# A change to a kernel

A Trainium2 kernel in Tile. Each change is traced through the code before it is run; then its result is given, and at the end why.

## The kernel

This version passes the check below. Parts that the changes do not touch are left out, as marked.

~~~python
from contextlib import ExitStack
import numpy as np
import concourse.bass as bass
import concourse.tile as tile
from concourse import mybir
from concourse._compat import with_exitstack
F32 = mybir.dt.float32
I32 = mybir.dt.int32
AF = mybir.ActivationFunctionType
ALU = mybir.AluOpType
AX = mybir.AxisListType
PSUM = bass.MemoryType.PSUM
P = 128
C = 256
H = W = 32
N = H * W
NJ = 64
KS = 6
E = 8
Q = 256
EPS = 1e-5
SLOTS = 256
TILES = (2 * N + E * (SLOTS - 1)) // SLOTS
_PAR = [
    ("wq", 256), ("wk", 256), ("wv", 256), ("wo", 512), ("w2", 128), ("z3", 47),
    ("dw", 36), ("dwb", 1), ("pw", 4), ("w1x", 1), ("w1y", 1), ("cb1", 1), ("cb2", 1), ("cb3", 1),
    ("bo", 2), ("rw", 64),
]
_CST = [
    ("ident", 128), ("gavg", 128), ("base", 512), ("basef", 128),
    ("gq", 1), ("cx", 1), ("cy", 8), ("rev", 64),
    ("ones", 128), ("before", 128), ("full", 256), ("tiles", (E - 1) * TILES), ("form", 12),
]
def _columns(spec):
    at, out = 0, {}
    for name, n in spec:
        out[name] = slice(at, at + n)
        at += n
    return out, at
PAR, NPAR = _columns(_PAR)
CST, NCST = _columns(_CST)
STEPS = 128
TURNS = STEPS // 2
def second_form(b, table, n):
    return n % 2 == 1
def in_order(tc, free):
    last, loose = {}, {}
    def after(ins, before):
        tc.add_manual_dep(
            ins, before.name,
            mybir.DependencyInfo(mybir.DependencyClass.NoSync, mybir.DependencyReason.DATA),
            reason="in order",
        )
    for ins in tc.nc.cur_bb.bb.instructions:
        before, others = last.get(ins.engine), loose.setdefault(ins.engine, [])
        if before is not None and (ins.name in free or not others):
            after(ins, before)
        if ins.name in free:
            others.append(ins)
        else:
            for other in others:
                after(ins, other)
# ... lines 63 to 65 left out
def tile_conv_attn_hybrid(ctx: ExitStack, tc: tile.TileContext, x, par, qw, w1, w2_, cst, out):
    nc = tc.nc
    NB = x.shape[0]
    cpool = ctx.enter_context(tc.tile_pool(name="const", bufs=1))
    one = ctx.enter_context(tc.tile_pool(name="one", bufs=1))
    small = ctx.enter_context(tc.tile_pool(name="small", bufs=2))
    t8 = ctx.enter_context(tc.tile_pool(name="t8", bufs=7))
    t2 = ctx.enter_context(tc.tile_pool(name="t2", bufs=11))
    hpool = ctx.enter_context(tc.tile_pool(name="h", bufs=1))
    wpool = ctx.enter_context(tc.tile_pool(name="w", bufs=3))
    abpool = ctx.enter_context(tc.tile_pool(name="ab", bufs=2))
    dram = ctx.enter_context(tc.tile_pool(name="dram", bufs=3, space=bass.MemoryType.DRAM))
    ps_s = ctx.enter_context(tc.tile_pool(name="ps_s", bufs=1, space=PSUM))
    ps_h = ctx.enter_context(tc.tile_pool(name="ps_h", bufs=2, space=PSUM))
    ps_a = ctx.enter_context(tc.tile_pool(name="ps_a", bufs=1, space=PSUM))
    ps_m = ctx.enter_context(tc.tile_pool(name="ps_m", bufs=2, space=PSUM))
    def big(name):
        return t8.tile([P, 2, N], F32, tag="t8", name=name)
    def low(name, shape=(P, 2, Q)):
        return t2.tile(list(shape), F32, tag="t2", name=name)
    def psum(name):
        return ps_m.tile([P, 512], F32, tag="ps", name=name)
    def tokens(name):
        return big(name).rearrange("p a (m d) -> p (a m) d", d=C)
    def acc(name):
        return ps_a.tile([P, 512], F32, tag="acc", name=name)
    attending = sorting = False
    def aside(name):
        return psum(name) if attending else acc(name)
    def xin(b):
        return x[b].rearrange("(k p) h w -> p k (h w)", p=P)
    xb0 = big("xb")
    nc.sync.dma_start(out=xb0, in_=xin(0))
    cs = cpool.tile([P, NCST], F32, name="cs")
    nc.scalar.dma_start(out=cs, in_=cst)
    pr_ = cpool.tile([P, NPAR], F32, name="pr_")
    nc.scalar.dma_start(out=pr_, in_=par)
    qwt = cpool.tile([P, 2, C], F32, name="qwt")
    nc.sync.dma_start(out=qwt, in_=qw.rearrange("(k p) e -> p k e", p=P))
    def par_(name):
        return pr_[:, PAR[name]]
    def cst_(name):
        return cs[:, CST[name]]
    ident = cst_("ident")
# ... lines 110 to 114 left out
    base = cst_("base")
    rev = cst_("rev")
    pw = par_("pw")
    pwf = cpool.tile([P, 4, 32], F32, name="pwf")
    nc.vector.tensor_copy(pwf, pw.unsqueeze(2).to_broadcast([P, 4, 32]))
    frames = [cpool.tile([P, 36, 2, W + 2], F32, name=f"qp{n}") for n in range(2)]
    for qp in frames:
        nc.gpsimd.memset(qp, 0.0)
    c3s = [cpool.tile([P, 2, 2, 16], F32, name=f"c3{n}") for n in range(2)]
    for c3 in c3s:
        nc.gpsimd.memset(c3, 0.0)
    kvd = cpool.tile([P, 2, P], F32, name="kvd")
    nc.gpsimd.memset(kvd, 0.0)
    ncb2 = cpool.tile([P, 1], F32, name="ncb2")
    nc.vector.tensor_scalar(ncb2, par_("cb2"), -1.0, None, ALU.mult)
    lin_ = cpool.tile([P, 2], F32, name="lin_")
    lp = psum("lin")
    nc.tensor.matmul(lp[:, 0:1], lhsT=par_("w2"), rhs=par_("w1y"), start=True, stop=True)
    nc.vector.tensor_copy(lin_[:, 0:1], lp[:, 0:1])
    nc.vector.tensor_copy(lin_[:, 1:2], par_("cb2"))
    lp = psum("lin")
    nc.tensor.matmul(
        lp[:, 0:2], lhsT=par_("z3")[:, 15:16].to_broadcast([P, P]), rhs=lin_, start=True, stop=True
    )
    lin = cpool.tile([P, 2, 12], F32, name="lin")
    nc.vector.tensor_scalar(lin[:, 0], cst_("form"), lp[:, 0:1], None, ALU.mult)
    nc.vector.tensor_scalar(lin[:, 1], cst_("form"), lp[:, 1:2], par_("cb3"), ALU.mult, ALU.add)
    def inside(qp, k, h):
        return qp.rearrange("p (f r) k x -> p r f k x", f=4)[:, 4 * h : 4 * h + 4, :, k, 1 : W + 1]
    def halves(h):
        return slice(h * 512, (h + 1) * 512)
    def quarter(q):
        return slice(q * Q, (q + 1) * Q)
    def run(steps):
        for _ in steps:
            pass
    xss = [nc.dram_tensor(f"xs{n}", [TILES * SLOTS, C], F32, kind="Internal").ap() for n in range(2)]
    power = cpool.tile([P, 8], F32, name="power")
    nc.vector.memset(power, -0.5)
    sents = set()
    zero = low("zero", (P, C))
    nc.vector.memset(zero, 0.0)
    run0, run1, run2 = (cpool.tile([P, 14, E], F32, name=f"run{n}") for n in range(3))
    for r in (run0, run1, run2):
        nc.vector.memset(r, 0.0)
    chosen = run0[:, 5:14]
    ends = cpool.tile([P, 9], F32, name="ends")
    nc.vector.memset(ends, 0.0)
    def prep(b, xb, st):
        qp = frames[b % 2]
        stats = small.tile([P, 2, 2, 6], F32, name="stats")
        mv = small.tile([P, 2, 2], F32, name="mv")
# ... lines 167 to 172 left out
        nc.tensor.matmul(gm[:, 0:2], lhsT=cst_("gavg"), rhs=mv[:, :, 0], start=True, stop=True)
        gmean = small.tile([P, 2], F32, name="gmean")
        nc.vector.tensor_copy(gmean, gm[:, 0:2])
        dm = small.tile([P, 2], F32, name="dm")
# ... lines 177 to 181 left out
        nc.tensor.matmul(gv[:, 0:2], lhsT=cst_("gavg"), rhs=dm, start=True, stop=True)
        grs = small.tile([P, 2], F32, name="grs")
# ... lines 184 to 188 left out
        for k in range(2):
            nc.vector.tensor_scalar(
                xn[:, k, :], xb[:, k, :], gmean[:, k : k + 1], grs[:, k : k + 1], ALU.subtract, ALU.mult
            )
            yield
        for k in range(2):
            for h in range(2):
                qs = (aside if h else psum)("qs")
                nc.tensor.matmul(qs, lhsT=wq[:, k, :], rhs=xn[:, k, halves(h)], start=True, stop=True)
                nc.scalar.copy(inside(qp, k, h), qs.rearrange("p (r f x) -> p r f x", f=4, x=W))
            yield
        oc = one.tile([P, 16, 8], F32, name="oc")
        dw = par_("dw")
        for t in range(KS * KS):
# ... lines 203 to 205 left out
            if t == 0:
                nc.vector.tensor_scalar(oc, tap, dw[:, 0:1], par_("dwb"), ALU.mult, ALU.add)
            else:
                nc.vector.scalar_tensor_tensor(oc, tap, dw[:, t : t + 1], oc, ALU.mult, ALU.add)
            if t % 3 == 2:
                yield
        oa = one.tile([P, 2, NJ], F32, name="oa")
        nc.scalar.activation(
            oa.rearrange("p k (y x) -> p k y x", x=8), oc.rearrange("p (y k) x -> p k y x", k=2), AF.Gelu
        )
        yield
        op = aside("op")
        for g in range(2):
            for c in range(2):
                nc.tensor.matmul(
                    op.rearrange("p (c k g j) -> p c k g j", c=2, k=2, g=2)[:, c, :, g, :],
                    lhsT=pw[:, 2 * g + c : 2 * g + c + 1].to_broadcast([P, P]), rhs=oa, start=True, stop=True,
                )
        opf = psum("opf")
        nc.tensor.matmul(
            opf[:, 0:128].rearrange("p (k j) -> p k j", k=2),
            lhsT=pwf.rearrange("p a x -> p (a x)"), rhs=oa, start=True, stop=True,
        )
        gk = one.tile([P, 640], F32, name="gk")
        nc.scalar.activation(gk[:, 0:512], op, AF.Tanh)
        nc.scalar.activation(gk[:, 512:640], opf[:, 0:128], AF.Tanh)
        yield
        nc.vector.scalar_tensor_tensor(gk[:, 0:512], gk[:, 0:512], 4.0, base, ALU.mult, ALU.add)
        nc.vector.scalar_tensor_tensor(gk[:, 512:640], gk[:, 512:640], 4.0, cst_("basef"), ALU.mult, ALU.add)
        nc.vector.tensor_scalar(gk, gk, 2.0 / 7.0, -1.0, ALU.mult, ALU.add)
        ft = one.tile([P, 2 * NJ], F32, name="ft")
        nc.vector.tensor_scalar(ft, gk[:, 512:640], -1.0, cst_("gq"), ALU.mult, ALU.add)
        yield
        fl = one.tile([P, 2 * NJ], F32, name="fl")
        nc.scalar.activation(fl, ft, AF.Abs)
        nc.scalar.activation(fl, fl, AF.Ln, bias=1.0)
        yield
        nc.vector.tensor_scalar(ft, ft, 0.0, 2.0, ALU.is_ge, ALU.mult)
        nc.vector.scalar_tensor_tensor(ft, ft, -1.0, fl, ALU.add, ALU.mult)
        yield
        fp = aside("fp")
        nc.tensor.transpose(fp[:, 0:128], ft, ident)
        fr = one.tile([P, 2, 64], F32, name="fr")
        fpv = fp[:, 0:128].rearrange("p (g c x) -> p c g x", g=2, c=2)
        nc.vector.tensor_copy(fr[:, 0].rearrange("p (g x) -> p g x", g=2), fpv[:, 0])
        nc.vector.tensor_copy(
            fr[:, 1].rearrange("p (h g y) -> p h g y", h=2, g=2),
            fpv[:, 1].rearrange("p g (h y) -> p h g y", h=2),
        )
        fd = dram.tile([2, NJ, P], F32, name="fd")
        nc.sync.dma_start(out=fd.rearrange("k j f -> (k j) f"), in_=fr.rearrange("p c f -> p (c f)"))
        st["fd"] = fd
        c3 = c3s[b % 2]
        fdv = fd.rearrange("k (m q) (x h g y) -> q g m k h x y", q=4, x=2, h=2, g=2)
        for q in (2, 3):
            for g in range(2):
                r0 = 32 * q + 16 * g
                for k in range(2):
                    nc.sync.dma_start(out=c3[r0 : r0 + 16, k], in_=fdv[q, g, :, k, :, 1, :])
        yield
        nc.vector.tensor_scalar(gk[:, 0:512], gk[:, 0:512], 1.0, 16.0, ALU.add, ALU.mult)
        yield
        hx = one.tile([P, 256], F32, name="hx")
        nc.scalar.activation(hx, gk[:, 0:256], AF.Abs, bias=cst_("cx"))
        nc.scalar.activation(hx, hx, AF.Relu, bias=1.0, scale=-1.0)
        wt = big("wt")
        wt = wt.rearrange("p a (t f) -> p (a t) f", f=256)
        xt = big("xt")
        xt = xt.rearrange("p a (t k c) -> p (a t) k c", k=2, c=P)
        cy = cst_("cy")
        yield
        for t in range(0, 10, 2):
            if t:
                w2_ = wt[:, t - 2 : t, :]
                nc.gpsimd.tensor_tensor(w2_, w2_, hx.unsqueeze(1).to_broadcast([P, 2, 256]), ALU.mult)
            if t < 8:
                tp = aside("tp")
                tpv = tp.rearrange("p (t k c) -> p t k c", k=2, c=P)
                for u in range(2):
                    for k in range(2):
                        nc.tensor.transpose(tpv[:, u, k, :], xn[:, k, (t + u) * P : (t + u + 1) * P], ident)
                nc.scalar.copy(xt[:, t : t + 2], tpv)
                for u in (t, t + 1):
# ... lines 289 to 316 left out
        kd = small.tile([P, 2, P], F32, name="kd")
        nc.vector.tensor_scalar(kd, kp[:, 0:256].rearrange("p (k j) -> p k j", k=2), 0.125, None, ALU.mult)
        vt = small.tile([P, 2, P], F32, name="vt")
# ... lines 320 to 326 left out
    def terms(b, k, h, part):
        number = 4 * k + 2 * h + part
        fd = sts[b]["fd"].rearrange("k (s r) f -> k r s f", r=2)
        ta = abpool.tile([P, 16, 2, 32], F32, name="ta")
        nb = abpool.tile([P, 16, 2, 16], F32, name="nb")
        nc_ = abpool.tile([P, 2, 8, 16], F32, name="nc")
# ... lines 333 to 339 left out
        def scale():
            nc.scalar.activation(taf, taf, AF.Identity, bias=par_("cb1"), scale=par_("w1x"))
            nc.vector.tensor_scalar(nbf, nbf, par_("w1y"), -1.0, ALU.mult, ALU.mult)
        def second():
            cps = [psum("cp") for _ in range(2)]
            for r, g in ((0, 0), (1, 1), (0, 1), (1, 0)):
                rs, gs = slice(64 * r, 64 * r + 64), slice(64 * g, 64 * g + 64)
                nc.tensor.matmul(
                    cps[r][gs, 0:128], lhsT=par_("w2")[rs, gs], rhs=nb[rs, 1::2, g, :],
                    start=True, stop=True, tile_position=(64 * r, 64 * g),
                )
            for r in range(2):
                nc.scalar.activation(
                    nc_[:, r].rearrange("p s y -> p (s y)"), cps[r][:, 0:128], AF.Identity, bias=ncb2,
                )
        return (ta, nb, nc_, b, number), scale, second
    def first_layer(terms_, n):
        ta, nb, nc_, of, number = terms_
        h1 = hpool.tile([P, 2, 16, W], F32, name="h1", bufs=6)
        a = ta[:, n].unsqueeze(2).to_broadcast([P, 2, 16, W])
        b = nb[:, n].unsqueeze(3).to_broadcast([P, 2, 16, W])
        if second_form(of, number, n):
            nc.vector.tensor_tensor(h1, a, b, ALU.max)
            return h1, nc_[:, :, n // 2]
        nc.gpsimd.tensor_tensor(h1, a, b, ALU.subtract)
        return h1, None
    def rectify(h1, nc_):
        if nc_ is None:
            nc.scalar.activation(h1, h1, AF.Relu)
    def second_layer(h1, nc_):
        h2p = ps_h.tile([P, 2, 512], F32, tag="h2p", name="h2p")
# ... lines 371 to 376 left out
        h2 = hpool.tile([P, 2, 512], F32, name="h2", bufs=6)
# ... lines 378 to 385 left out
    def third_layer(st, k, h, part, h2s):
        if part == 0:
            st["sim"] = ps_s.tile([P, 512], F32, tag="sim", name="sim")
# ... lines 389 to 409 left out
    def softmax(st, k, h, ss, o, bank):
        ex = low("ex", (P, 4, 128))
        def each_head(src, op, name):
            part = small.tile([P, 32], F32, name=name + "p")
            nc.vector.tensor_reduce(part, src.rearrange("p c (j m) -> p (c j) m", m=16), AX.X, op)
            head = small.tile([P, 8], F32, name=name)
            nc.vector.tensor_reduce(
                head.rearrange("p (c g) -> p c g", g=2),
                part.rearrange("p (c q g) -> p c g q", q=4, g=2), AX.X, op,
            )
            return head
        def combine(src, head, op):
            for c in range(4):
                nc.vector.tensor_tensor(
                    ex[:, c].rearrange("p (q g m) -> p q g m", q=4, g=2),
                    src[:, c].rearrange("p (q g m) -> p q g m", q=4, g=2),
                    head[:, 2 * c : 2 * c + 2].unsqueeze(1).unsqueeze(3).to_broadcast([P, 4, 2, 16]), op,
                )
        def turn(src, name):
            tp = bank(name)
            for i in range(4):
                nc.tensor.transpose(tp[:, i * P : (i + 1) * P], src[:, i * P : (i + 1) * P], ident)
            return tp
# ... lines 433 to 441 left out
        at = low("at", (P, 512))
# ... lines 443 to 448 left out
    def statistics(src, mv):
        s6 = small.tile([P, 6], F32, name="ls6")
        nc.vector.bn_stats(s6, src)
        nc.vector.bn_aggr(mv, s6)
    def factors(mv, n):
        rs = small.tile([P, n], F32, name="lrs")
        nc.vector.tensor_scalar(rs, mv[:, :, 1], EPS, None, ALU.add)
        sh = small.tile([P, n], F32, name="lsh")
        nc.vector.tensor_scalar(sh, mv[:, :, 0], -1.0, None, ALU.mult)
        yield
        nc.gpsimd.tensor_tensor(rs, rs, power[:, 0:n], ALU.pow)
        nc.gpsimd.tensor_tensor(sh, sh, rs, ALU.mult)
        yield
        return rs, sh
    def normalize(src, dst, m0, by):
        rs, sh = by
        for m in range(rs.shape[1]):
            nc.scalar.activation(
                dst[:, m0 + m, :], src[:, m0 + m, :], AF.Identity, bias=sh[:, m : m + 1], scale=rs[:, m : m + 1]
            )
    def attention(b, st, o, rt):
# ... lines 470 to 472 left out
        def residual_bias(h):
            for k in range(2):
                xh = x[:, k, halves(h)]
                nc.scalar.activation(xh, xh, AF.Identity, bias=par_("bo")[:, k : k + 1])
        def to_query(h):
# ... lines 478 to 496 left out
            mv = small.tile([P, 4, 2], F32, name="lmv")
# ... lines 498 to 528 left out
        xu = dram.tile([N, C], F32, name="xu")
        uns = []
        def finish(q):
            mv = small.tile([P, 2, 2], F32, name="lmv2")
# ... lines 533 to 562 left out
        def others():
            for f in list(finishing):
                if next(f, f) is f:
                    finishing.remove(f)
        def slots(todo, last):
            sg = None
            for n in range(len(todo) + 1):
# ... lines 570 to 600 left out
        def upper():
            nonlocal attending
            residual_bias(0)
            yield
            yield from to_query(0)
            attending = True
            yield from slots([(q, mp) for q in range(2) for mp in range(2)], False)
            attending = False
        def rest():
            nonlocal attending, sorting, ut, lqs
            for n, _ in enumerate(softmax(st, 1, 1, st["last"], o, psum)):
                if n == 1:
                    residual_bias(1)
                yield
            yield from to_query(1)
            ut = tokens("ut")
            lqs = low("lqs", (P, Q))
            attending = True
            for n, _ in enumerate(slots([(q, mp) for q in range(4) for mp in range(2 if q < 2 else 0, 4)], True)):
                if n % 3 == 0:
                    yield
                    others()
                yield
                others()
            attending = False
            while finishing:
                yield
                others()
            attending = sorting = True
            yield from route(lqs, rt)
            attending = sorting = False
            xs, group = xss[b % 2], f"slots{b}"
            for n in range(16):
                m, c = divmod(n, 2)
                sent = nc.gpsimd.indirect_dma_start(
                    out=xs[:, :], out_offset=bass.IndirectOffsetOnAxis(ap=rt["slot"][:, c, m : m + 1], axis=0),
                    in_=ut[:, m, :], in_offset=None,
                )
                if n:
                    tc.declare_no_dep(sent.ins, group=group, reason="other slots")
                tc.add_to_no_dep_group(group, sent.ins)
                sents.add(sent.ins.name)
                yield
            rt.update(xs=xs, xu=xu)
            mixtures.append((b, experts(b, rt)))
        return upper(), rest()
    def route(lqs, rt):
        def wide(a):
            return a.unsqueeze(2).to_broadcast([P, 8, E])
        def held(name, shape, dtype=F32):
            return small.tile(list(shape), dtype, name=name)
        revv = rev.rearrange("p (m e) -> p m e", e=E)
        bank = acc("lp")
        def part(n, size=64):
            a = bank[:, Q + 64 * n : Q + 64 * n + size]
            return a.rearrange("p (m e) -> p m e", e=E) if size == 64 else a
        for c in range(2):
            nc.tensor.transpose(bank[:, c * P : (c + 1) * P], lqs[:, c * P : (c + 1) * P], ident)
        lg = part(0)
        nc.vector.tensor_copy(
            lg.rearrange("p (q c) e -> p q c e", c=2),
            bank[:, 0:Q].rearrange("p (c q e) -> p q c e", c=2, q=4)[:, :, :, 0:E],
        )
        def pick(name):
            m = one.tile([P, 8], F32, name="m" + name)
            nc.vector.tensor_reduce(m, lg, AX.X, ALU.max)
            eq, first = part(1), part(2, 8)
            nc.vector.tensor_tensor(eq, lg, wide(m), ALU.is_equal)
            nc.vector.tensor_tensor(eq, eq, revv, ALU.mult)
            nc.vector.tensor_reduce(first, eq, AX.X, ALU.max)
            oh = one.tile([P, 8, E], F32, name="oh" + name)
            nc.vector.tensor_tensor(oh, wide(first), revv, ALU.is_equal)
            return m, oh
        m1, oh1 = pick("1")
        yield
        nc.vector.scalar_tensor_tensor(lg, oh1, -1e30, lg, ALU.mult, ALU.add)
        m2, oh2 = pick("2")
        nc.vector.tensor_tensor(chosen[:, 0:8], oh1, oh2, ALU.add)
        nc.vector.tensor_tensor(m1, m1, m2, ALU.subtract)
        yield
        ws = [held(f"weight{c}", (P, 8)) for c in range(2)]
        nc.scalar.activation(m1, m1, AF.Tanh, scale=0.5)
        sums = one.tile([P, 9, E], F32, name="sums")
        nc.vector.tensor_tensor(run1[:, 4:13], run0[:, 4:13], run0[:, 3:12], ALU.add)
        nc.vector.tensor_tensor(run2[:, 4:13], run1[:, 4:13], run1[:, 2:11], ALU.add)
        nc.vector.tensor_tensor(sums, run2[:, 4:13], run2[:, 0:9], ALU.add)
        yield
        cnt = psum("cnt")[:, 0:72].rearrange("p (m e) -> p m e", e=E)
        nc.tensor.matmul(cnt, lhsT=cst_("before"), rhs=chosen, start=True, stop=False, skip_group_check=True)
        nc.tensor.matmul(cnt, lhsT=cst_("ones"), rhs=sums, start=False, stop=True, skip_group_check=True)
        need = one.tile([P, E, E, 4], F32, name="need")
        nc.vector.tensor_tensor(
            need, cnt[:, 8, :].unsqueeze(1).unsqueeze(3).to_broadcast([P, E, E, 4]),
            cst_("full").rearrange("p (e f n) -> p e f n", e=E, f=E), ALU.is_gt,
        )
        nc.vector.tensor_reduce(ends[:, 1:9], need.rearrange("p e f n -> p e (f n)"), AX.X, ALU.add)
        for c in range(2):
            nc.vector.tensor_scalar(ws[c], m1, 0.5 - c, 0.5, ALU.mult, ALU.add)
        yield
        at = part(3)
        nc.vector.scalar_tensor_tensor(
            at, ends[:, 0:8].unsqueeze(1).to_broadcast([P, 8, E]), float(SLOTS), cnt[:, 0:8, :], ALU.mult, ALU.add
        )
        place = one.tile([P, 2, 8], F32, name="place")
        for c, oh in enumerate((oh1, oh2)):
            nc.vector.tensor_tensor(part(1), at, oh, ALU.mult)
            nc.vector.tensor_reduce(place[:, c], part(1), AX.X, ALU.add)
        slot = held("slot", (P, 2, 8), I32)
        nc.vector.tensor_copy(slot, place)
        yield
        which = one.tile([P, TILES, E - 1], F32, name="which")
        nc.vector.tensor_tensor(
            which, ends[:, 1:8].unsqueeze(1).to_broadcast([P, TILES, E - 1]),
            cst_("tiles").rearrange("p (t e) -> p t e", e=E - 1), ALU.is_le,
        )
        whose = one.tile([P, TILES], F32, name="whose")
        nc.vector.tensor_reduce(whose, which, AX.X, ALU.add)
        expert = held("expert", (P, TILES), I32)
        nc.vector.tensor_copy(expert, whose)
        yield
        rt.update(slot=slot, expert=expert, w=ws)
    def experts(b, rt):
        xs = rt["xs"]
        yv = dram.tile([TILES * SLOTS, C], F32, name="ys")
        tiles = {}
        def fetch(t):
            xl = low("xl")
            nc.sync.dma_start(out=xl, in_=xs[t * SLOTS : (t + 1) * SLOTS, :].rearrange("(s p) c -> p s c", p=P))
            tiles[t] = [None, None, xl]
        def weights(t):
            e = nc.sync.value_load(rt["expert"][0:1, t : t + 1], min_val=0, max_val=E - 1)
            f1 = wpool.tile([P, 2 * C + 2], F32, name="w1")
            nc.sync.dma_start(out=f1, in_=w1[bass.ds(e, 1)].rearrange("e p c -> (e p) c"))
            f2 = wpool.tile([P, 3 * C], F32, name="w2")
            nc.sync.dma_start(out=f2, in_=w2_[bass.ds(e, 1)].rearrange("e p c -> (e p) c"))
            tiles[t][0:2] = f1, f2
        fetch(0)
        yield
        fetch(1)
        weights(0)
        yield
        for n in range(TILES + 2):
            if n >= 2:
                _, f2, ht = tiles.pop(n - 2)
                yp = psum("yp").rearrange("p (s c) -> p s c", s=2)
                for s in range(2):
                    for f in range(2):
                        nc.tensor.matmul(
                            yp[:, s, :], lhsT=ht[:, f, s * P : (s + 1) * P], rhs=f2[:, f * C : (f + 1) * C],
                            start=(f == 0), stop=(f == 1),
                        )
                yt = low("yt")
                nc.vector.tensor_tensor(
                    yt, yp, f2[:, 2 * C :].unsqueeze(1).to_broadcast([P, 2, C]), ALU.add
                )
                nc.sync.dma_start(
                    out=yv[(n - 2) * SLOTS : (n - 1) * SLOTS, :].rearrange("(s p) c -> p s c", p=P), in_=yt
                )
            if n + 2 < TILES:
                fetch(n + 2)
            if n + 1 < TILES:
                weights(n + 1)
            if 1 <= n <= TILES:
                f1, _, xg = tiles[n - 1]
                hp = psum("hp").rearrange("p (f i) -> p f i", f=2)
                for f in range(2):
                    for k in range(2):
                        nc.tensor.matmul(
                            hp[:, f, :], lhsT=f1[:, k * C + f * P : k * C + (f + 1) * P], rhs=xg[:, k, :],
                            start=(k == 0), stop=(k == 1),
                        )
                ht = low("ht")
                for f in range(2):
                    nc.scalar.activation(ht[:, f, :], hp[:, f, :], AF.Gelu, bias=f1[:, 2 * C + f : 2 * C + f + 1])
                tiles[n - 1][2] = ht
            if n < TILES:
                xl = tiles[n][2]
                tp = aside("tp").rearrange("p (k i) -> p k i", k=2)
                for k in range(2):
                    for s in range(2):
                        nc.tensor.transpose(tp[:, k, s * P : (s + 1) * P], xl[:, s, k * P : (k + 1) * P], ident)
                xg = low("xg")
                nc.scalar.copy(xg, tp)
                tiles[n][2] = xg
            if n < TILES + 1:
                yield
        sums.append((b, combine(b, rt, yv)))
    def combine(b, rt, yv):
        xu, slot = rt["xu"], rt["slot"]
        got, xc = {}, {}
        for n in range(22):
            if n >= 8 and n % 4 == 0:
                xl = xc.pop(n // 4 - 2)
                tp = psum("op").rearrange("p (k i) -> p k i", k=2)
                for k in range(2):
                    for u in range(2):
                        nc.tensor.transpose(tp[:, k, u * P : (u + 1) * P], xl[:, u, k * P : (k + 1) * P], ident)
                ot = low("ot")
                nc.scalar.copy(ot, tp)
                nc.sync.dma_start(
                    out=out[b].rearrange("(k p) h w -> p k (h w)", p=P)[:, :, quarter(n // 4 - 2)], in_=ot
                )
            if 3 <= n < 19:
                m, c = divmod(n - 3, 2)
                xl = xc[m // 2][:, m % 2, :]
                nc.vector.scalar_tensor_tensor(xl, got[m][:, c, :], rt["w"][c][:, m : m + 1], xl, ALU.mult, ALU.add)
            if n < 16:
                m, c = divmod(n, 2)
                if n % 4 == 0:
                    xc[m // 2] = low("xc")
                    nc.sync.dma_start(out=xc[m // 2], in_=xu.rearrange("(m p) c -> p m c", p=P)[:, m : m + 2, :])
                if c == 0:
                    got[m] = low("gs")
                nc.gpsimd.indirect_dma_start(
                    out=got[m][:, c, :], out_offset=None, in_=yv[:, :],
                    in_offset=bass.IndirectOffsetOnAxis(ap=slot[:, c, m : m + 1], axis=0),
                )
            yield
    class Side:
        def __init__(self, prep_steps):
            self.prep, self.waiting, self.busy, self.left = prep_steps, [], True, True
        def step(self):
            busy = False
            if self.waiting and not (sorting and self.busy):
                busy = self.busy
                self.busy = next(self.waiting[0], None)
                if self.busy is None:
                    self.waiting.pop(0)
                    self.busy = True
            if self.left and not busy and not sorting:
                self.left = next(self.prep, self) is not self
        def finish(self):
            while self.left or self.waiting:
                self.step()
    sts, os_, xres = [{} for _ in range(NB)], {}, {}
    first = prep(0, xb0, sts[0])
# ... lines 837 to 839 left out
    table, scale, second = terms(0, 0, 0, 0)
# ... lines 841 to 849 left out
    mains, mixtures, sums = [], [], []
    def place(t):
        b, s = divmod(t, STEPS)
        return b, s // 64, s // 32 % 2
    def logits(t):
        b, k, h = place(t)
        ss = third_layer(sts[b], k, h, t // 4 % 8, h2s[:4])
        del h2s[:4]
        if ss is None:
            return None
        if (k, h) == (0, 0):
            os_[b] = big("o")
        if (k, h) == (1, 1):
            sts[b]["last"] = ss
        else:
            return softmax(sts[b], k, h, ss, os_[b], aside)
    def residual(b):
        xres[b] = big("x")
        nc.sync.dma_start(out=xres[b], in_=xin(b))
    def advance(what):
        for steps in list(what):
            if next(steps[1], what) is what:
                what.remove(steps)
    def mix(b, i):
        of = mixtures[0][0] if mixtures else NB
        if of == b - 2 and b < NB - 1:
            due = i in (24, 26) or i > 26 and i % 2 and i not in (35, 37, 39, 61, 63)
        elif of == b - 3:
            due = i in (3, 7, 9)
        else:
            due = b == NB - 1 and (i >= TURNS - 2 if of == b - 1 else of < b and i > 9 and (i % 2 or i % 3 == 0))
        if due:
            step(mixtures)
    def step(what):
        if what and next(what[0][1], what) is what:
            what.pop(0)
    for n in range(NB * TURNS):
        b, i = divmod(n, TURNS)
        if i == 0:
            steps = iter(())
            if b + 1 < NB:
                xb = big("xb")
                nc.sync.dma_start(out=xb, in_=xin(b + 1))
                steps = prep(b + 1, xb, sts[b + 1])
            side = Side(steps)
        if b == 0 and i in (8, 16):
            nc.sync.dma_start(
                out=xss[i // 8 - 1].rearrange("(t p) c -> p t c", p=P),
                in_=zero.unsqueeze(1).to_broadcast([P, TILES * SLOTS // P, C]),
            )
        if i == 46:
            residual(b)
        coming_ = (n // 8 + 1) * 16
        if coming_ < total and n % 8 == 0:
            b_, k_, h_ = place(coming_)
            coming, scale, second = terms(b_, k_, h_, coming_ // 16 % 2)
        if n % 8 == 6 and coming_ < total:
            table = coming
        new = []
        if n + 2 < NB * TURNS:
            new = [first_layer(table, (2 * n + 4 + r) % 16) for r in range(2)]
        h1s += new
        h2s += [second_layer(*h1s.pop(0)) for _ in range(2)]
        for h in new:
            rectify(*h)
# ... lines 915 to 949 left out
def _blocks(mats):
    a = np.zeros((P, len(mats) // 2, P), np.float32)
    for n, m in enumerate(mats):
        k, g = divmod(n, 2)
        a[g * 64 : (g + 1) * 64, k, g * 64 : (g + 1) * 64] = m
    return a.reshape(P, -1)
def _params(i):
    def twice(a):
        a = np.asarray(a).reshape(64, -1)
        return np.concatenate([a, a], 0)
# ... lines 960 to 964 left out
    w2 = i["L0_conv_cpb_w2"].T
    router = np.zeros((C, 32), np.float32)
    router[:, :E] = i["L1_ffn_router_w"].T
    cols = {
# ... lines 969 to 975 left out
        "dwb": twice(i["L0_conv_b_off_dw"]),
        "pw": pw.reshape(P, 4),
        "w1x": twice(i["L0_conv_cpb_w1"][:, 0]),
        "w1y": twice(i["L0_conv_cpb_w1"][:, 1]),
        "cb1": twice(i["L0_conv_cpb_b1"]),
        "cb2": twice(i["L0_conv_cpb_b2"]),
        "cb3": np.broadcast_to(i["L0_conv_cpb_b3"].reshape(1, 1), (P, 1)),
        "bo": i["L0_conv_b_out"].reshape(2, P).T,
        "rw": router.reshape(2, P, 32).transpose(1, 0, 2).reshape(P, 64),
    }
    return np.concatenate([cols[n] for n, _ in _PAR], 1)
def _constants():
    p = np.arange(P)
    j = np.arange(NJ)
    grid = np.stack([j % 8, j // 8])
    cols = {
        "ident": np.eye(P),
        "gavg": (p[:, None] // 8 == p[None, :] // 8) / 8.0,
        "base": np.broadcast_to(np.repeat(grid[:, None, :], 4, 1).reshape(1, 512), (P, 512)),
        "basef": np.tile(grid[(p // 32) % 2], (1, 2)),
        "gq": (2.0 * (p % 32) / 31.0 - 1.0)[:, None],
        "cx": (-0.5 - p % 32)[:, None],
        "cy": -0.5 - (4 * np.arange(8)[None, :] + p[:, None] // 32),
        "rev": np.broadcast_to(np.tile(E - np.arange(E), 8)[None, :], (P, 64)),
        "ones": np.ones((P, P)),
        "before": p[:, None] < p[None, :],
        "full": np.broadcast_to(
            np.where(
                (np.arange(E)[None, :] <= np.arange(E)[:, None])[:, :, None], SLOTS * np.arange(4.0), 4.0 * N
            ).reshape(1, 256),
            (P, 256),
        ),
        "tiles": np.broadcast_to(np.repeat(np.arange(TILES), E - 1)[None, :], (P, (E - 1) * TILES)),
        "form": np.array(
            [
                [second_form(b, 2 * kh + s // 16, s % 16) for b in range(3) for kh in range(4)]
# ... lines 1012 to 1014 left out
    }
    return np.concatenate([cols[n].astype(np.float32) for n, _ in _CST], 1)
def arrays_of(inputs):
    i = {k: np.asarray(v) for k, v in inputs.items()}
    def rows(a):
        return a.reshape(E, 2, P, C).transpose(0, 2, 1, 3).reshape(E, P, 2 * C)
    b1 = i["L1_ffn_b1"].reshape(E, 2, P).transpose(0, 2, 1)
    return {
        "in_x": i["x"], "in_par": _params(i), "in_qw": i["L1_attn_q_weight"],
        "in_w1": np.concatenate([rows(i["L1_ffn_w1"]), b1], 2),
        "in_w2": np.concatenate([rows(i["L1_ffn_w2"]), np.broadcast_to(i["L1_ffn_b2"][:, None], (E, P, C))], 2),
        "in_cst": _constants(),
    }
def kernel(**inputs):
# ... lines 1029 to 1032 left out
    args = [
        nc.dram_tensor(name, a.shape, mybir.dt.from_np(a.dtype), kind="ExternalInput").ap()
        for name, a in arrays.items()
    ]
    out = nc.dram_tensor("out_x", arrays["in_x"].shape, F32, kind="ExternalOutput").ap()
# ... lines 1038 to 1042 left out
~~~

## The check

Each version is built for the chip and then run in the instruction-level simulator with its race detector on. The run must end, and the outputs must be finite and agree with the reference within bounds. A version can fail by a data race, a semaphore race, a deadlock, NaN or inf, wrong values, a read of memory that it has not written, or a refusal by the build. The simulator fills memory that was never written with NaN and refuses most reads of bytes that still belong to an earlier tile. Tile gives a tile its slot at its first write; tiles of one tag take their slots in the order in which the code first writes them, while other ready work may be reordered; a deadlock over slots is found when the kernel is built.

## Change 1, to the kernel above

~~~diff
--- before.py
+++ after.py
@@ -19,17 +19,20 @@
 E = 8
 Q = 256
 EPS = 1e-5
-SLOTS = 256
-TILES = (2 * N + E * (SLOTS - 1)) // SLOTS
+LARGE, SMALL = 256, 128
+def tiles_of(slots):
+    return (2 * N + E * (slots - 1)) // slots
+TILES = tiles_of(SMALL) + 1
+ROWS = max(tiles_of(LARGE) * LARGE, TILES * SMALL)
 _PAR = [
     ("wq", 256), ("wk", 256), ("wv", 256), ("wo", 512), ("w2", 128), ("z3", 47),
     ("dw", 36), ("dwb", 1), ("pw", 4), ("w1x", 1), ("w1y", 1), ("cb1", 1), ("cb2", 1), ("cb3", 1),
     ("bo", 2), ("rw", 64),
 ]
 _CST = [
-    ("ident", 128), ("gavg", 128), ("base", 512), ("basef", 128),
-    ("gq", 1), ("cx", 1), ("cy", 8), ("rev", 64),
-    ("ones", 128), ("before", 128), ("full", 256), ("tiles", (E - 1) * TILES), ("form", 12),
+    ("ident", 128), ("gavg", 128), ("base", 128), ("basef", 128),
+    ("gq", 1), ("cx", 1), ("cy", 8), ("rev", 8),
+    ("one", 1), ("before", 128), ("full", 8), ("upto", E * E), ("tiles", TILES), ("form", 12),
 ]
 def _columns(spec):
     at, out = 0, {}
@@ -72,7 +75,8 @@
     t8 = ctx.enter_context(tc.tile_pool(name="t8", bufs=7))
     t2 = ctx.enter_context(tc.tile_pool(name="t2", bufs=11))
     hpool = ctx.enter_context(tc.tile_pool(name="h", bufs=1))
-    wpool = ctx.enter_context(tc.tile_pool(name="w", bufs=3))
+    w1pool = ctx.enter_context(tc.tile_pool(name="w1", bufs=2))
+    w2pool = ctx.enter_context(tc.tile_pool(name="w2", bufs=2))
     abpool = ctx.enter_context(tc.tile_pool(name="ab", bufs=2))
     dram = ctx.enter_context(tc.tile_pool(name="dram", bufs=3, space=bass.MemoryType.DRAM))
     ps_s = ctx.enter_context(tc.tile_pool(name="ps_s", bufs=1, space=PSUM))
@@ -148,7 +152,7 @@
     def run(steps):
         for _ in steps:
             pass
-    xss = [nc.dram_tensor(f"xs{n}", [TILES * SLOTS, C], F32, kind="Internal").ap() for n in range(2)]
+    xss = [nc.dram_tensor(f"xs{n}", [ROWS, C], F32, kind="Internal").ap() for n in range(2)]
     power = cpool.tile([P, 8], F32, name="power")
     nc.vector.memset(power, -0.5)
     sents = set()
@@ -209,34 +213,36 @@
                 nc.vector.scalar_tensor_tensor(oc, tap, dw[:, t : t + 1], oc, ALU.mult, ALU.add)
             if t % 3 == 2:
                 yield
-        oa = one.tile([P, 2, NJ], F32, name="oa")
-        nc.scalar.activation(
-            oa.rearrange("p k (y x) -> p k y x", x=8), oc.rearrange("p (y k) x -> p k y x", k=2), AF.Gelu
-        )
+        nc.scalar.activation(oc, oc, AF.Gelu)
+        oa = oc.rearrange("p (y k) x -> p k y x", k=2)
         yield
         op = aside("op")
         for g in range(2):
             for c in range(2):
                 nc.tensor.matmul(
-                    op.rearrange("p (c k g j) -> p c k g j", c=2, k=2, g=2)[:, c, :, g, :],
+                    op.rearrange("p (c k g y x) -> p c k g y x", c=2, k=2, g=2, x=8)[:, c, :, g, :, :],
                     lhsT=pw[:, 2 * g + c : 2 * g + c + 1].to_broadcast([P, P]), rhs=oa, start=True, stop=True,
                 )
         opf = psum("opf")
         nc.tensor.matmul(
-            opf[:, 0:128].rearrange("p (k j) -> p k j", k=2),
+            opf[:, 0:128].rearrange("p (k y x) -> p k y x", k=2, x=8),
             lhsT=pwf.rearrange("p a x -> p (a x)"), rhs=oa, start=True, stop=True,
         )
         gk = one.tile([P, 640], F32, name="gk")
         nc.scalar.activation(gk[:, 0:512], op, AF.Tanh)
         nc.scalar.activation(gk[:, 512:640], opf[:, 0:128], AF.Tanh)
         yield
-        nc.vector.scalar_tensor_tensor(gk[:, 0:512], gk[:, 0:512], 4.0, base, ALU.mult, ALU.add)
+        for c in range(2):
+            gc = gk[:, c * 256 : (c + 1) * 256].rearrange("p (n j) -> p n j", j=NJ)
+            nc.vector.scalar_tensor_tensor(
+                gc, gc, 4.0, base[:, c * NJ : (c + 1) * NJ].unsqueeze(1).to_broadcast([P, 4, NJ]), ALU.mult, ALU.add
+            )
         nc.vector.scalar_tensor_tensor(gk[:, 512:640], gk[:, 512:640], 4.0, cst_("basef"), ALU.mult, ALU.add)
         nc.vector.tensor_scalar(gk, gk, 2.0 / 7.0, -1.0, ALU.mult, ALU.add)
         ft = one.tile([P, 2 * NJ], F32, name="ft")
         nc.vector.tensor_scalar(ft, gk[:, 512:640], -1.0, cst_("gq"), ALU.mult, ALU.add)
         yield
-        fl = one.tile([P, 2 * NJ], F32, name="fl")
+        fl = gk[:, 512:640]
         nc.scalar.activation(fl, ft, AF.Abs)
         nc.scalar.activation(fl, fl, AF.Ln, bias=1.0)
         yield
@@ -245,7 +251,7 @@
         yield
         fp = aside("fp")
         nc.tensor.transpose(fp[:, 0:128], ft, ident)
-        fr = one.tile([P, 2, 64], F32, name="fr")
+        fr = ft.rearrange("p (c f) -> p c f", c=2)
         fpv = fp[:, 0:128].rearrange("p (g c x) -> p c g x", g=2, c=2)
         nc.vector.tensor_copy(fr[:, 0].rearrange("p (g x) -> p g x", g=2), fpv[:, 0])
         nc.vector.tensor_copy(
@@ -265,7 +271,7 @@
         yield
         nc.vector.tensor_scalar(gk[:, 0:512], gk[:, 0:512], 1.0, 16.0, ALU.add, ALU.mult)
         yield
-        hx = one.tile([P, 256], F32, name="hx")
+        hx = gk[:, 0:256]
         nc.scalar.activation(hx, gk[:, 0:256], AF.Abs, bias=cst_("cx"))
         nc.scalar.activation(hx, hx, AF.Relu, bias=1.0, scale=-1.0)
         wt = big("wt")
@@ -627,7 +633,7 @@
                 yield
                 others()
             attending = sorting = True
-            yield from route(lqs, rt)
+            yield from route(lqs, rt, LARGE if b == NB - 1 else SMALL)
             attending = sorting = False
             xs, group = xss[b % 2], f"slots{b}"
             for n in range(16):
@@ -644,12 +650,12 @@
             rt.update(xs=xs, xu=xu)
             mixtures.append((b, experts(b, rt)))
         return upper(), rest()
-    def route(lqs, rt):
+    def route(lqs, rt, slots_):
         def wide(a):
             return a.unsqueeze(2).to_broadcast([P, 8, E])
         def held(name, shape, dtype=F32):
             return small.tile(list(shape), dtype, name=name)
-        revv = rev.rearrange("p (m e) -> p m e", e=E)
+        revv = rev.unsqueeze(1).to_broadcast([P, 8, E])
         bank = acc("lp")
         def part(n, size=64):
             a = bank[:, Q + 64 * n : Q + 64 * n + size]
@@ -687,19 +693,25 @@
         yield
         cnt = psum("cnt")[:, 0:72].rearrange("p (m e) -> p m e", e=E)
         nc.tensor.matmul(cnt, lhsT=cst_("before"), rhs=chosen, start=True, stop=False, skip_group_check=True)
-        nc.tensor.matmul(cnt, lhsT=cst_("ones"), rhs=sums, start=False, stop=True, skip_group_check=True)
-        need = one.tile([P, E, E, 4], F32, name="need")
+        nc.tensor.matmul(cnt, lhsT=cst_("one").to_broadcast([P, P]), rhs=sums, start=False, stop=True, skip_group_check=True)
+        most = N // slots_
+        need = bank[:, Q + 64 : Q + 64 + 8 * most].rearrange("p (e n) -> p e n", e=E)
         nc.vector.tensor_tensor(
-            need, cnt[:, 8, :].unsqueeze(1).unsqueeze(3).to_broadcast([P, E, E, 4]),
-            cst_("full").rearrange("p (e f n) -> p e f n", e=E, f=E), ALU.is_gt,
+            need, cnt[:, 8, :].unsqueeze(2).to_broadcast([P, E, most]),
+            cst_("full")[:, :: slots_ // SMALL].unsqueeze(1).to_broadcast([P, E, most]), ALU.is_gt,
         )
-        nc.vector.tensor_reduce(ends[:, 1:9], need.rearrange("p e f n -> p e (f n)"), AX.X, ALU.add)
+        many = one.tile([P, E], F32, name="many")
+        nc.vector.tensor_reduce(many, need, AX.X, ALU.add)
+        nc.vector.tensor_tensor(
+            part(1), many.unsqueeze(1).to_broadcast([P, E, E]), cst_("upto").rearrange("p (e f) -> p e f", e=E), ALU.mult
+        )
+        nc.vector.tensor_reduce(ends[:, 1:9], part(1), AX.X, ALU.add)
         for c in range(2):
             nc.vector.tensor_scalar(ws[c], m1, 0.5 - c, 0.5, ALU.mult, ALU.add)
         yield
         at = part(3)
         nc.vector.scalar_tensor_tensor(
-            at, ends[:, 0:8].unsqueeze(1).to_broadcast([P, 8, E]), float(SLOTS), cnt[:, 0:8, :], ALU.mult, ALU.add
+            at, ends[:, 0:8].unsqueeze(1).to_broadcast([P, 8, E]), float(slots_), cnt[:, 0:8, :], ALU.mult, ALU.add
         )
         place = one.tile([P, 2, 8], F32, name="place")
         for c, oh in enumerate((oh1, oh2)):
@@ -708,10 +720,10 @@
         slot = held("slot", (P, 2, 8), I32)
         nc.vector.tensor_copy(slot, place)
         yield
-        which = one.tile([P, TILES, E - 1], F32, name="which")
+        which = bank[:, 0 : TILES * (E - 1)].rearrange("p (t e) -> p t e", e=E - 1)
         nc.vector.tensor_tensor(
             which, ends[:, 1:8].unsqueeze(1).to_broadcast([P, TILES, E - 1]),
-            cst_("tiles").rearrange("p (t e) -> p t e", e=E - 1), ALU.is_le,
+            cst_("tiles").unsqueeze(2).to_broadcast([P, TILES, E - 1]), ALU.is_le,
         )
         whose = one.tile([P, TILES], F32, name="whose")
         nc.vector.tensor_reduce(whose, which, AX.X, ALU.add)
@@ -721,68 +733,74 @@
         rt.update(slot=slot, expert=expert, w=ws)
     def experts(b, rt):
         xs = rt["xs"]
-        yv = dram.tile([TILES * SLOTS, C], F32, name="ys")
-        tiles = {}
+        slots_ = LARGE if b == NB - 1 else SMALL
+        several = LARGE // slots_
+        rounds = -(-tiles_of(slots_) // several)
+        yv = dram.tile([rounds * LARGE, C], F32, name=f"ys{slots_}")
+        rows, tokens_, first, second = {}, {}, {}, {}
+        def at(t):
+            return slice(t * LARGE, (t + 1) * LARGE)
         def fetch(t):
-            xl = low("xl")
-            nc.sync.dma_start(out=xl, in_=xs[t * SLOTS : (t + 1) * SLOTS, :].rearrange("(s p) c -> p s c", p=P))
-            tiles[t] = [None, None, xl]
-        def weights(t):
-            e = nc.sync.value_load(rt["expert"][0:1, t : t + 1], min_val=0, max_val=E - 1)
-            f1 = wpool.tile([P, 2 * C + 2], F32, name="w1")
-            nc.sync.dma_start(out=f1, in_=w1[bass.ds(e, 1)].rearrange("e p c -> (e p) c"))
-            f2 = wpool.tile([P, 3 * C], F32, name="w2")
-            nc.sync.dma_start(out=f2, in_=w2_[bass.ds(e, 1)].rearrange("e p c -> (e p) c"))
-            tiles[t][0:2] = f1, f2
+            rows[t] = low("xl")
+            nc.sync.dma_start(out=rows[t], in_=xs[at(t), :].rearrange("(s p) c -> p s c", p=P))
+        def weights(t, pool, width, w, name):
+            f = pool.tile([P, 2, width], F32, name=name)
+            for u in range(several):
+                n = t * several + u
+                e = nc.sync.value_load(rt["expert"][0:1, n : n + 1], min_val=0, max_val=E - 1)
+                nc.sync.dma_start(out=f[:, u, :], in_=w[bass.ds(e, 1)].rearrange("e p c -> (e p) c"))
+            return f
         fetch(0)
         yield
         fetch(1)
-        weights(0)
-        yield
-        for n in range(TILES + 2):
+        first[0] = weights(0, w1pool, 2 * C + 2, w1, "w1")
+        yield
+        for n in range(rounds + 2):
             if n >= 2:
-                _, f2, ht = tiles.pop(n - 2)
+                f2, ht = second.pop(n - 2), tokens_.pop(n - 2)
                 yp = psum("yp").rearrange("p (s c) -> p s c", s=2)
                 for s in range(2):
                     for f in range(2):
                         nc.tensor.matmul(
-                            yp[:, s, :], lhsT=ht[:, f, s * P : (s + 1) * P], rhs=f2[:, f * C : (f + 1) * C],
-                            start=(f == 0), stop=(f == 1),
+                            yp[:, s, :], lhsT=ht[:, f, s * P : (s + 1) * P],
+                            rhs=f2[:, s * several // 2, f * C : (f + 1) * C], start=(f == 0), stop=(f == 1),
                         )
                 yt = low("yt")
-                nc.vector.tensor_tensor(
-                    yt, yp, f2[:, 2 * C :].unsqueeze(1).to_broadcast([P, 2, C]), ALU.add
-                )
-                nc.sync.dma_start(
-                    out=yv[(n - 2) * SLOTS : (n - 1) * SLOTS, :].rearrange("(s p) c -> p s c", p=P), in_=yt
-                )
-            if n + 2 < TILES:
+                nc.vector.tensor_tensor(yt, yp, f2[:, 0:several, 2 * C :].to_broadcast([P, 2, C]), ALU.add)
+                nc.sync.dma_start(out=yv[at(n - 2), :].rearrange("(s p) c -> p s c", p=P), in_=yt)
+            if n + 2 < rounds:
                 fetch(n + 2)
-            if n + 1 < TILES:
-                weights(n + 1)
-            if 1 <= n <= TILES:
-                f1, _, xg = tiles[n - 1]
+            if n < rounds:
+                second[n] = weights(n, w2pool, 3 * C, w2_, "w2")
+            if 1 <= n <= rounds:
+                f1, xg = first.pop(n - 1), tokens_[n - 1]
                 hp = psum("hp").rearrange("p (f i) -> p f i", f=2)
                 for f in range(2):
-                    for k in range(2):
-                        nc.tensor.matmul(
-                            hp[:, f, :], lhsT=f1[:, k * C + f * P : k * C + (f + 1) * P], rhs=xg[:, k, :],
-                            start=(k == 0), stop=(k == 1),
+                    for u in range(several):
+                        us = slice(u * slots_, (u + 1) * slots_)
+                        for k in range(2):
+                            nc.tensor.matmul(
+                                hp[:, f, us], lhsT=f1[:, u, k * C + f * P : k * C + (f + 1) * P], rhs=xg[:, k, us],
+                                start=(k == 0), stop=(k == 1),
+                            )
+                tokens_[n - 1] = ht = low("ht")
+                for f in range(2):
+                    for u in range(several):
+                        us = slice(u * slots_, (u + 1) * slots_)
+                        nc.scalar.activation(
+                            ht[:, f, us], hp[:, f, us], AF.Gelu, bias=f1[:, u, 2 * C + f : 2 * C + f + 1]
                         )
-                ht = low("ht")
-                for f in range(2):
-                    nc.scalar.activation(ht[:, f, :], hp[:, f, :], AF.Gelu, bias=f1[:, 2 * C + f : 2 * C + f + 1])
-                tiles[n - 1][2] = ht
-            if n < TILES:
-                xl = tiles[n][2]
+            if n + 1 < rounds:
+                first[n + 1] = weights(n + 1, w1pool, 2 * C + 2, w1, "w1")
+            if n < rounds:
+                xl = rows.pop(n)
                 tp = aside("tp").rearrange("p (k i) -> p k i", k=2)
                 for k in range(2):
                     for s in range(2):
                         nc.tensor.transpose(tp[:, k, s * P : (s + 1) * P], xl[:, s, k * P : (k + 1) * P], ident)
-                xg = low("xg")
+                tokens_[n] = xg = low("xg")
                 nc.scalar.copy(xg, tp)
-                tiles[n][2] = xg
-            if n < TILES + 1:
+            if n < rounds + 1:
                 yield
         sums.append((b, combine(b, rt, yv)))
     def combine(b, rt, yv):
@@ -895,7 +913,7 @@
         if b == 0 and i in (8, 16):
             nc.sync.dma_start(
                 out=xss[i // 8 - 1].rearrange("(t p) c -> p t c", p=P),
-                in_=zero.unsqueeze(1).to_broadcast([P, TILES * SLOTS // P, C]),
+                in_=zero.unsqueeze(1).to_broadcast([P, ROWS // P, C]),
             )
         if i == 46:
             residual(b)
@@ -991,21 +1009,17 @@
     cols = {
         "ident": np.eye(P),
         "gavg": (p[:, None] // 8 == p[None, :] // 8) / 8.0,
-        "base": np.broadcast_to(np.repeat(grid[:, None, :], 4, 1).reshape(1, 512), (P, 512)),
+        "base": np.broadcast_to(grid.reshape(1, 128), (P, 128)),
         "basef": np.tile(grid[(p // 32) % 2], (1, 2)),
         "gq": (2.0 * (p % 32) / 31.0 - 1.0)[:, None],
         "cx": (-0.5 - p % 32)[:, None],
         "cy": -0.5 - (4 * np.arange(8)[None, :] + p[:, None] // 32),
-        "rev": np.broadcast_to(np.tile(E - np.arange(E), 8)[None, :], (P, 64)),
-        "ones": np.ones((P, P)),
+        "rev": np.broadcast_to(E - np.arange(E)[None, :], (P, E)),
+        "one": np.ones((P, 1)),
         "before": p[:, None] < p[None, :],
-        "full": np.broadcast_to(
-            np.where(
-                (np.arange(E)[None, :] <= np.arange(E)[:, None])[:, :, None], SLOTS * np.arange(4.0), 4.0 * N
-            ).reshape(1, 256),
-            (P, 256),
-        ),
-        "tiles": np.broadcast_to(np.repeat(np.arange(TILES), E - 1)[None, :], (P, (E - 1) * TILES)),
+        "full": np.broadcast_to(SMALL * np.arange(8.0)[None, :], (P, 8)),
+        "upto": np.broadcast_to((np.arange(E)[None, :] <= np.arange(E)[:, None]).reshape(1, E * E), (P, E * E)),
+        "tiles": np.broadcast_to(np.arange(TILES)[None, :], (P, TILES)),
         "form": np.array(
             [
                 [second_form(b, 2 * kh + s // 16, s % 16) for b in range(3) for kh in range(4)]
~~~

### Trace

1. Hunks in order.
- Constants: `SLOTS` becomes `LARGE, SMALL = 256, 128`. `TILES` and `ROWS` are derived, and `_CST` is shrunk.
- Pools: `wpool` (3 bufs) becomes `w1pool` and `w2pool` (2 each).
- `xss` has `ROWS` rows.
- `prep`: `oa` is a view of `oc`, `fl` and `hx` are views of `gk`, `fr` is a view of `ft`, and `base` is broadcast.
- `route`: takes `slots_`. `need`, the prefix product and `which` go into the `acc` PSUM bank, and `many` is new.
- `experts`: rounds of 256 rows with one or two experts each, and new DRAM sizes.
- Zero fill, and `_constants` for the new columns.

2. Counts. `tiles_of(256)` = 4088//256 = 15. `tiles_of(128)` = (2048+1016)//128 = 23. So `TILES` = 24 and `ROWS` = max(3840, 3072) = 3840, the former size. Rounds are ceil(23/2) = 12 for SMALL and 15 for LARGE. SMALL reads xs rows 0..3071 and LARGE 0..3839. The fill covers `ROWS // P` = 30 blocks of 128, so every row read is finite. The largest SMALL slot is below 23*128 = 2944, inside `yv` (3072 rows). Round 11 reads expert columns 22 and 23, both inside 24.

3. `oc` in place. `oa` is `[P,2,8,8]` with steps 8, 16, 1. The output view `(c k g y x)` has 2·2·2·8·8 = 512 columns, and picking c and g leaves k, y, x. The `opf` view has 2·8·8 = 128. The order (k, y·8+x) is the old `(k j)`. One partition dim and three free dims suit the 4-D operand form. `oc` comes from a one-buffer pool, so the next `prep` writes it after these matmuls by its tile dependency.

4. `base`: the old columns were (c, four copies, j). The new `base[:, c*64:(c+1)*64]` broadcast over 4 gives the same values, since `grid.reshape(1,128)` is row c, then j.

5. Does `fl = gk[:, 512:640]` destroy something still needed? Its last printed reader is `ft = ... gk[:, 512:640]`, emitted before the Abs. The later scaling touches `gk[:, 0:512]` only. `fr` over `ft`: the transpose reads `ft` first, both copies read PSUM `fp`, and together they write all 128 columns before the DMA. Tile tracks the write-after-read. `hx` over `gk[:, 0:256]`: the Abs is elementwise in place. Lines 289 to 316 are left out, so whether they read the x half of `gk` is not visible; the printed loop takes x weights through `hx`.

6. `route`, SMALL: `most` = 8, so `need` takes bank columns 320..383, exactly `part(1)`. `full` gives 0,128,...,896, and a count of at most 1024 yields ceil(count/128). LARGE: `most` = 4 and `full[:, ::2]` gives 0,256,512,768, which is right. `many` is reduced to SBUF before `part(1)` is overwritten. `upto[e,f]` is f<=e, so the reduction over f yields the running sum into `ends[:, 1:9]`, as before. `rev` broadcasts over m to the old pattern. `one` broadcast to `[P,P]` is the old all-ones stationary, in the form `pw` already uses.

7. PSUM legality. The Trainium skill's PSUM page says a VectorE instruction may take at most one tensor input from PSUM. `need` reads `cnt` and an SBUF constant; the product reads `many` and `upto`, both SBUF; `which` reads `ends` and `tiles`, both SBUF. All writes are fp32. `which` takes columns 0..167, where the transposed logits lay; those were copied to `part(0)` at column 256 before. `whose` reads it before the route ends.

8. Does the bank now live too long? The `acc` tag has one buffer, and `which` prolongs it by one yield. `attending = sorting = True` surrounds all of `route`, so `aside` picks `psum` and `prep` is held by `not sorting`. No printed `acc` request falls between.

9. Weights. `w1` order: 0 before the loop, 1 at n=0, 2 at n=1 after `hp` and Gelu used and popped 0. `w2` order: 0 at n=0, 1 at n=1, 2 at n=2 after the `yp` matmuls and the bias add used 0. Middle trip n=6: `second[6]` reuses the buffer of 4, consumed at the head of that trip. Last SMALL trips: n=12 uses `first[11]`, n=13 uses `second[11]`. Two buffers suffice, and consumers precede every refill.

10. Operands. SMALL: `f2[:, s*2//2]` is expert s of the round, matching rows s*128. `us` splits `hp` and `xg` at 128, with `f1[:, u]`. LARGE: `s*1//2` is 0 for both s, and `u` is only 0, so the unwritten second half is not read. The add broadcasts `f2[:, 0:1]` for LARGE and takes it at full shape for SMALL. Each `hp` group closes before the next start flag, so clearing bits of the bank spoils no open sum.

11. Space. Weights: 2·4112 + 2·6144 = 20512 bytes against 3·2056 + 3·3072 = 15384, so +5128. Constants lose 384+56+127+248+81−64 = 832 columns, 3328 bytes. Pool `one` loses `oa`, `fl`, `fr` (512 each), `hx` (1024), `need` (1024) and `which` (420), about 4000. SBUF use falls on balance.

12. Pace. Old experts needed 18 yields, 19 calls: `mix` gives 16 for `of == b - 2` (24, 26, then 14 odd turns), plus 3, 7, 9. SMALL now needs 16 calls, so `combine` is appended near i=59, earlier than before. Can this exhaust the eleven `low` buffers? `combine` holds about two `xc`, three `got` and a brief `ot`. `experts(b)` has then ended, and the next starts at i=24. `softmax` and `lqs` add few. The stepping of `sums` is in left-out lines 915 to 949, so the peak cannot be fully formed. `slot`, `expert` and the weights (two buffers) are released earlier for SMALL, which loosens them. The last batch keeps 19 calls.

13. Does the second load of `expert`, now made for `w2` too, meet an overwritten tile? It belongs to the same tracked tile, and its last read at n=11 comes before `combine` ends. SMALL has four `value_load`s per round on SP; each value feeds the next DMA only.

14. The xs reuse: the scatter of b+2 follows the reads of `experts(b)` by tracked DRAM dependency. Only scatters of one group are declared independent, and their slots are distinct because `ends` times `slots_` spaces the experts.

15. Weighing: no printed line shows a fault. The riskiest new access is the `acc` bank reused for `need`, the prefix product and `which`; it is closed by `attending = sorting = True` around `route` and by `many` being reduced to SBUF first. The remaining doubt is slot pressure from the earlier `combine` and the hidden use of `gk`. The forecast is a pass.

Verdict before the run: it passes the check (chance of passing: 75 in 100).

### Result

The version passed the check.

## Why change 1 passed

A near version was refused by the build:

~~~text
AssertionError: scalar_tensor_tensor: in1 lowers to [[767, 128], [64, 2], [0, 4], [1, 64]], which has 3 free dimensions of more than one element; the compiler back end takes at most two besides the partition dimension (contiguous dimensions merge: slice or rearrange the operand so that they do, or issue one scalar_tensor_tensor per outer index) (the compiler back end: "ScalarTensorTensor instruction requires 2D or 3D inputs")
  line 1053, in kernel: tile_conv_attn_hybrid(tc, *args, out)
  line 856, in tile_conv_attn_hybrid: next(first)
  line 236, in prep: nc.vector.scalar_tensor_tensor(
~~~

From that version to this one:

~~~diff
--- before.py
+++ after.py
@@ -233,9 +233,9 @@
         nc.scalar.activation(gk[:, 512:640], opf[:, 0:128], AF.Tanh)
         yield
-        gkv = gk[:, 0:512].rearrange("p (c n j) -> p c n j", c=2, j=NJ)
-        nc.vector.scalar_tensor_tensor(
-            gkv, gkv, 4.0, base.rearrange("p (c j) -> p c j", c=2).unsqueeze(2).to_broadcast([P, 2, 4, NJ]),
-            ALU.mult, ALU.add,
-        )
+        for c in range(2):
+            gc = gk[:, c * 256 : (c + 1) * 256].rearrange("p (n j) -> p n j", j=NJ)
+            nc.vector.scalar_tensor_tensor(
+                gc, gc, 4.0, base[:, c * NJ : (c + 1) * NJ].unsqueeze(1).to_broadcast([P, 4, NJ]), ALU.mult, ALU.add
+            )
         nc.vector.scalar_tensor_tensor(gk[:, 512:640], gk[:, 512:640], 4.0, cst_("basef"), ALU.mult, ALU.add)
         nc.vector.tensor_scalar(gk, gk, 2.0 / 7.0, -1.0, ALU.mult, ALU.add)
@@ -696,5 +696,5 @@
         nc.tensor.matmul(cnt, lhsT=cst_("one").to_broadcast([P, P]), rhs=sums, start=False, stop=True, skip_group_check=True)
         most = N // slots_
-        need = part(1, 8 * most).rearrange("p (e n) -> p e n", e=E)
+        need = bank[:, Q + 64 : Q + 64 + 8 * most].rearrange("p (e n) -> p e n", e=E)
         nc.vector.tensor_tensor(
             need, cnt[:, 8, :].unsqueeze(2).to_broadcast([P, E, most]),
@@ -734,8 +734,8 @@
     def experts(b, rt):
         xs = rt["xs"]
-        yv = dram.tile([ROWS, C], F32, name="ys")
         slots_ = LARGE if b == NB - 1 else SMALL
         several = LARGE // slots_
         rounds = -(-tiles_of(slots_) // several)
+        yv = dram.tile([rounds * LARGE, C], F32, name=f"ys{slots_}")
         rows, tokens_, first, second = {}, {}, {}, {}
         def at(t):
~~~

The place where the near version broke was the shrunken `base`. The full 512-column constant became 128 columns that must be repeated four times inside each coordinate half.

The near version did this in one instruction. Its operand lowered to `[[767, 128], [64, 2], [0, 4], [1, 64]]`. The steps 64, 0 and 1 cannot merge, so three free dimensions remain, and the build message allows `scalar_tensor_tensor` at most two besides the partition dimension. The rule comes from that message.

This version runs `for c in range(2):` with `base[:, c * NJ : (c + 1) * NJ].unsqueeze(1).to_broadcast([P, 4, NJ])`. Each in1 then has only (0, 4) and (1, 64), while `gc` is contiguous. The old kernel's `base` was a plain 512-column slice, so the limit never arose.

The build stopped in `prep`, before `route`. There `part(1, 8 * most)` with `most` = 8 has size 64 and already returns a three-dimensional view, so the following `"p (e n) -> p e n"` would likely be refused too (not run). The direct slice `bank[:, Q + 64 : Q + 64 + 8 * most]` avoids that.

Elsewhere the code holds: two weight buffers suffice because each refill follows the last reader, and `TILES` = 24 covers 12 rounds of two experts.

On a chip. No chip run of this version is shown, and a pass in the simulator leaves that open.

The trace in hindsight. The forecast was right, but the deciding risk was not closed. Step 4 confirmed the values of the broadcast `base` and never counted its free dimensions against the limit of `scalar_tensor_tensor`. Steps 9 and 10, on refills and expert indexing, carry most of the rest.

The recounts agree: 15 and 23 tiles, +5128 bytes of weights, 832 columns, 16 calls.

Step 12 rests on a guess: its schedule for `of == b - 2` also needs `b < NB - 1`, hence at least four batches. The value of `NB` is not printed. Steps 5, 8 and 12 also rested on left-out lines. The pass settles the doubt about `gk` for the checker only; a deadlock over `low` slots would have been found when the kernel was built.

To carry over. When a stored constant is replaced by a broadcast view in a `scalar_tensor_tensor`, count the free dimensions that cannot merge: the build takes at most two besides the partition dimension. Check the values separately.
